# A change to a kernel

A Trainium2 kernel in raw Bass. Each change is traced through the code before it is run; then its result is given, and at the end why.

## The inputs

From the reference program:

~~~python
kernel_name = 'mk_conv_attn_hybrid_d4_conv_nchw128_r4_6cc230'
~~~

The reference program's inputs, by name, type and shape:

~~~text
x: float32 [32, 32, 16, 16]
L0_conv_g: float32 [32]
L0_conv_w_qkv: float32 [384, 32]
L0_conv_mem_kv: float32 [2, 4, 32, 4]
L0_conv_w_out: float32 [32, 128]
L0_conv_b_out: float32 [32]
L1_conv_weight_comp: float32 [32, 169]
L1_conv_kpe: float32 [1, 1, 51, 51]
L2_attn_v_matrix: float32 [4, 8, 1, 32, 32]
L2_attn_q_matrix: float32 [4, 8, 1, 32, 32]
L2_ffn_router_w: float32 [32, 8]
L2_ffn_router_b: float32 [8]
L2_ffn_expert_w: float32 [8, 32, 32]
L2_ffn_expert_b: float32 [8, 32]
L3_attn_Wq: float32 [32, 32]
L3_attn_bq: float32 [32]
L3_attn_Wk: float32 [32, 32]
L3_attn_bk: float32 [32]
L3_attn_Wv: float32 [32, 32]
L3_attn_bv: float32 [32]
L3_attn_Wu: float32 [32, 64]
L3_attn_bu: float32 [64]
L3_attn_pos_w: float32 [1023]
L3_attn_ln_gamma: float32 [64]
L3_attn_ln_beta: float32 [64]
L3_attn_Wf: float32 [64, 32]
L3_attn_bf: float32 [32]
L3_ffn_ffn_w1: float32 [33, 19, 32, 128]
L3_ffn_ffn_b1: float32 [33, 19, 128]
L3_ffn_ffn_w2: float32 [33, 19, 128, 32]
L3_ffn_ffn_b2: float32 [33, 19, 32]
L3_ffn_wq: float32 [33, 19, 32, 32]
L3_ffn_wk: float32 [33, 19, 32, 32]
L3_ffn_wv: float32 [33, 19, 32, 32]
L3_ffn_wo: float32 [33, 19, 32, 32]
L3_ffn_attn_mask: bool [33, 19]
L3_ffn_ffn_mask: bool [33, 19]
~~~

## The kernel

This version passes the check below. Parts that the changes do not touch are left out, as marked.

~~~python
import concourse.bass as bass
import numpy as np
from concourse import mybir
from contextlib import ExitStack
F32 = mybir.dt.float32
BF16 = mybir.dt.bfloat16
I32 = mybir.dt.int32
ALU = mybir.AluOpType
ACT = mybir.ActivationFunctionType
AXX = mybir.AxisListType.X
B, C, H, W = 32, 32, 16, 16
N = H * W
J, G = 4, 8
S = N // 128
COLS = G * N
CH = 512
NCH = COLS // CH
QN = 4
NQ = N // QN
HEADS, DH = 4, 32
MEM = 4
KS, CONV_P = 51, 13
R = H - 1
CLASSES = 9
# ... lines 25 to 27 left out
E = 8
AH, AHD = 4, 8
NB, NOPS, HID = 33, 19, 128
EARLY = 128 + 2 * 23 * W + 384 + C + MEM + 128 + B + 2 + CONV_P ** 2
LASTING = 3 * 128 + AH * 32 + 32 + E + J + E + 2 * C + 9 + 7 * 128 + J * E + NOPS + NB + 1
EPS_GN, EPS_T, EPS_A = 1e-5, 1e-5, 1e-3
class Mem:
    pass
def gather_squares(pe, m, bank, sq, g, first, final):
    for q in range(QN):
# ... lines 38 to 57 stand in the diff
    n = len(parts)
    mean_ready = sem(name + "_mean_ready")
    centred = sem(name + "_centred")
# ... lines 61 to 63 left out
    inverted = sem(name + "_inverted")
    spread = sem(name + "_spread")
    scaled = sem(name + "_scaled")
    shifted = sem(name + "_shifted")
    ps = m.ps
# ... lines 69 to 71 left out
    def run_pe(pe):
# ... lines 73 to 78 left out
        for k in range(NCH):
            pe.wait_ge(squared, n * (k + 1))
            for g in (2 * k, 2 * k + 1):
# ... lines 82 to 88 stand in the diff
            dve.wait_ge(mean_ready, k + 1)
            if ready:
                ready(dve, k)
            for i in range(n):
# ... lines 93 to 100 stand in the diff
    def run_act(act):
        for k in range(NCH):
            for i in range(n):
# ... lines 104 to 106 left out
        act.activation(m.rstd[:, NQ:2 * NQ], ps[:, NCH, 0:NQ], ACT.Sqrt, bias=eps,
# ... lines 108 to 115 left out
    norm = Mem()
    norm.pe, norm.dve, norm.act, norm.done = run_pe, run_dve, run_act, scaled
    norm.shifted = shifted
    return norm
def instance_norm(nc, m, sem, name, src, dst, src_loaded, beside_sp, first_act=None, beside_pool=None, then_act=None):
# ... lines 121 to 124 left out
    done = sem(name + "_done")
    with nc.Block() as block:
        @block.vector
        def _(dve):
# ... lines 129 to 136 left out
            dve.reciprocal(m.inv8[:, :], m.std8[:, :]).then_inc(inv, 1)
            dve.wait_ge(inv, 1)
            for g in range(G):
                c = slice(g * N, (g + 1) * N)
                dve.tensor_scalar(dst[:, c], src[:, c], m.bag[:, 2 * g:2 * g + 1], m.inv8[:, g:g + 1],
                                  ALU.subtract, ALU.mult).then_inc(done, 1)
# ... lines 143 to 157 left out
def linear_attention(nc, m, sem):
    ps = m.ps
# ... lines 160 to 162 left out
    xn = m.tmpA
    squared = sem("la_squared")
    norm2_ready = sem("la_norm2_ready")
# ... lines 166 to 171 stand in the diff
    wvq_made = sem("la_wvq_made")
    classes = sem("la_classes")
    kmax_ready = sem("la_kmax_ready")
# ... lines 175 to 212 left out
    def tile(t, u):
        g, s = divmod(u, S)
        return t[:, :, :].rearrange("p (j g) n -> p j g n", j=J)[:, :, g, s * 128:(s + 1) * 128]
    def by_head(t):
        return t.rearrange("p (j h) -> p j h", j=J)
    with nc.Block() as block:
        @block.tensor
        def _(pe):
            for k in range(NCH):
                pe.wait_ge(squared, k + 1)
# ... lines 223 to 229 stand in the diff
            def project(w):
                p, u = order[w]
                j, g = unit(u)
                rows = slice(32 * j, 32 * j + 32)
                bank_free(pe, w)
                if p == "k":
                    mm = pe.matmul(ps[:, w % 4, :], m.wqkv[rows, 128:256], xn[rows, g * N:(g + 2) * N],
# ... lines 237 to 262 left out
            for w in range(3 * UN + LAG):
# ... lines 264 to 267 left out
                if w == UN + 5:
                    pe.wait_ge(memexp_done, 1)
                    pe.wait_ge(kt_copied, UN)
                    pe.transpose(ps[:, 4, 0:128], m.em[:, :], m.ident[:, :]).then_inc(memt_ready, 1)
# ... lines 272 to 306 left out
        def _(dve):
            own = sem("la_dve")
            dve.tensor_reduce(m.small[:, 0:1], m.memk[:, :], AXX, ALU.max).then_inc(memmax_ready, 1)
            dve.tensor_scalar(m.gs[:, :], m.gcol[:, :], float(C) ** 0.5, None, ALU.mult).then_inc(own, 1)
            dve.wait_ge(own, 1)
            dve.tensor_scalar(m.wqkv[:, :], m.wqkv[:, :], m.gs[:, 0:1], None, ALU.mult).then_inc(w_scaled, 1)
# ... lines 313 to 322 stand in the diff
            for u in range(UN):
                j, g = unit(u)
                b = j * G + g
# ... lines 326 to 332 left out
            dve.tensor_tensor(m.em[:, :].rearrange("p (b m) -> p b m", m=MEM),
                              m.memk[:, None, :].broadcast_to([128, B, MEM]),
                              m.knegmax[:, :, None].broadcast_to([128, B, MEM]), ALU.add).then_inc(memshift_done, 1)
            def normalise(u):
# ... lines 337 to 339 left out
                dve.tensor_reduce(by_head(m.qsum[:, st]), q, AXX, ALU.add).then_inc(qsum_ready, 1)
                dve.wait_ge(qsum_ready, u + 1)
                dve.reciprocal(m.qinv[:, st], m.qsum[:, st]).then_inc(qinv_ready, 1)
# ... lines 343 to 355 left out
            dve.tensor_reduce(m.memsum[:, :], m.em[:, :].rearrange("p (b m) -> p b m", m=MEM), AXX,
                              ALU.add).then_inc(memsum, 1)
            dve.wait_ge(memsum, 1)
            dve.wait_ge(kexp_done, 2 * UN)
            dve.tensor_tensor(m.ksum[:, :], m.ksum[:, :], m.memsum[:, :], ALU.add).then_inc(memsum, 1)
            dve.wait_ge(memsum, 2)
            dve.reciprocal(m.ksum[:, :], m.ksum[:, :]).then_inc(memsum, 1)
# ... lines 363 to 365 left out
            for q in range(B // 4):
                dve.wait_ge(ctx_ready, q + 1)
                dve.tensor_tensor(m.ct[:, 4 * q:4 * q + 4, :], ps[:, q % 4, :].rearrange("p (b d) -> p b d", b=4),
                                  m.blkone[:, None, :].broadcast_to([128, 4, 128]), ALU.mult).then_inc(ctx_copied, 1)
            dve.wait_ge(memsum, 4)
            dve.wait_ge(w2_ready, 1)
            dve.tensor_tensor(m.w2[:, :, :], ps[:, 4:6, :].rearrange("p a (b c) -> p (a b) c", c=C),
                              m.ksum[:, :, None].broadcast_to([128, B, C]), ALU.mult).then_inc(w2_scaled, 1)
            for k in range(NCH):
                c = slice(k * CH, (k + 1) * CH)
                dve.wait_ge(out_ready, k + 1)
                dve.scalar_tensor_tensor(m.x[:, c], ps[:, k, :], m.bout[:, 0:1], m.x[:, c],
                                         ALU.add, ALU.add).then_inc(added, 1)
        @block.scalar
        def _(act):
# ... lines 381 to 384 left out
            act.activation(m.rstd[:, NQ:2 * NQ], ps[:, 4, 0:NQ], ACT.Sqrt).then_inc(norm_ready, 1)
            def copy_transposed(p, u):
                j, g = unit(u)
                b = j * G + g
                if p == 0:
                    act.wait_ge(kt_ready, u + 1)
                    act.activation(ekt[:, b:b + 2, :].rearrange("p b n -> p (b n)"), ps[:, 4 + u % 4, :],
                                   ACT.Copy).then_inc(kt_copied, 1)
                else:
                    act.wait_ge(qt_ready, u + 1)
                    act.activation(tile(qf, u), ps[:, 4 + u % 4, :].rearrange("p (j n) -> p j n", j=J),
                                   ACT.Copy).then_inc(qt_copied, 1)
# ... lines 397 to 408 left out
            for u in range(UN + 4):
                if u < UN:
# ... lines 411 to 413 left out
                    act.activation(tile(vt, u), ps[:, (UN + 2 * u + 1) % 4, :].rearrange("p (j n) -> p j n", j=J),
                                   ACT.Copy).then_inc(v_copied, 1)
                if u == 2:
                    act.wait_ge(memt_ready, 1)
                    act.activation(m.emt[:, :], ps[:, 4, 0:128], ACT.Copy).then_inc(memt_copied, 1)
# ... lines 419 to 421 left out
        def _(sp):
            sp.wait_ge(classes, CLASSES)
            sp.dma_start(m.scratch_w, m.wclass[:, :, :]).then_inc(m.classes_stored, 16)
# ... lines 425 to 432 left out
        def _(pool):
# ... lines 434 to 440 left out
            for q, (lo, hi) in enumerate(CLASS_SPANS):
                n = hi - lo + 1
                pool.tensor_copy(m.wclass[:, :, R - hi:R - lo + 1],
                                 wc[:, CLASS0:CLASS0 + CLASSES, CLASS0 + q:CLASS0 + q + 1]
                                 .broadcast_to([C, CLASSES, n])).then_inc(classes, 1)
            pool.tensor_tensor(m.memv_b[:, :, :], m.memv[:, None, :].broadcast_to([128, B, 128]),
                               m.memmask[:, :, None].broadcast_to([128, B, 128]), ALU.mult).then_inc(memv_masked, 1)
            for u in range(UN):
                q = tile(qt, u).rearrange("p j (h d) -> p j h d", h=HEADS)
                pool.wait_ge(qinv_ready, u + 1)
                pool.tensor_tensor(q, q, by_head(m.qinv[:, 16 * u:16 * u + 16]).unsqueeze(3)
                                   .broadcast_to([128, J, HEADS, DH]), ALU.mult).then_inc(qnorm_done, 1)
def peripheral_convolution(nc, m, sem, d):
    ps = m.ps
    zt = m.tmpA
    T = m.big
# ... lines 457 to 471 left out
    with nc.Block() as block:
# ... lines 473 to 525 left out
        def _(act):
            for q in range(NCH):
                act.wait_ge(yt_ready, q + 1)
                act.activation(zt[:, :].rearrange("p (s g x) -> p g s x", s=S, g=G)[:, 2 * q:2 * q + 2],
                               ps[:, q, :].rearrange("p (g s x) -> p g s x", g=2, s=S),
                               ACT.Copy).then_inc(yt_copied, 1)
            for w in range(0, NT, 2):
                y, s = divmod(w, S)
                act.wait_ge(t_ready, w + 1)
                act.activation(T[:, s, y, :], ps[:, w % 4, :], ACT.Copy).then_inc(t_copied_a, 1)
            for ci in range(C // 4):
                act.wait_ge(out_ready, ci + 1)
                act.activation(m.co[:, ci, :], ps[:, (4 + ci) % 8, 0:N],
                               ACT.Copy).then_inc(out_copied, 1)
        @block.vector
        def _(dve):
            dve.wait_ge(turned, 1)
            dve.tensor_copy(m.kmat[:, :, :].rearrange("p s n -> p (s n)"), ps[:, 4, :]).then_inc(turned_copied, 1)
            for w in range(1, NT, 2):
                y, s = divmod(w, S)
                dve.wait_ge(t_ready, w + 1)
                dve.tensor_copy(T[:, s, y, :], ps[:, w % 4, :]).then_inc(t_copied_v, 1)
# ... lines 548 to 551 left out
            for k in range(NCH):
                c = slice(k * CH, (k + 1) * CH)
                dve.tensor_tensor(m.x[:, c], m.x[:, c], m.tmpB[:, c], ALU.add).then_inc(added, 1)
def linear_transformer(nc, m, sem):
    ps = m.ps
    zt = m.tmpA
    HALVES = range(2)
    GH = G // 2
# ... lines 560 to 562 left out
    zt_copied = sem("lt_zt_copied")
# ... lines 564 to 584 left out
    def bank_rg(hf):
        return ps[:, 5 + 2 * hf, 0:GH * 32]
    def by_batch(t):
        return t.rearrange("p (g d) -> p g d", g=GH)
    def spread(dve, dst, src):
        return dve.tensor_tensor(dst.rearrange("p g (j c) -> p g j c", j=J),
                                 src.unsqueeze(2).broadcast_to([128, GH, J, 32]),
                                 m.blkone[:, :].rearrange("p (j c) -> p j c", j=J).unsqueeze(1)
                                 .broadcast_to([128, GH, J, 32]), ALU.mult)
    norm = token_norm(m, sem, "ln1", [m.x], [m.z], EPS_T, m.blkmean)
    with nc.Block() as block:
        @block.tensor
# ... lines 597 to 610 stand in the diff
                                   zt[:, t * 128:(t + 1) * 128], zt[:, t * 128:(t + 1) * 128],
                                   start=(s == 0), stop=(s == S - 1))
                if g % GH == GH - 1:
                    mm.then_inc(g_ready[g // GH], 1)
            for L in range(LAYERS):
                for hf in HALVES:
                    pe.wait_ge(g_masked[hf], L + 1)
                    for g in range(GH * hf, GH * hf + GH):
# ... lines 619 to 622 left out
                for hf in HALVES:
                    pe.wait_ge(p_copied[hf], GH // 2 * (L + 1))
# ... lines 625 to 661 left out
        def _(dve):
            norm.dve(dve)
            for hf in HALVES:
                dve.wait_ge(g_ready[hf], 1)
                dve.tensor_tensor(half(gbd, hf), by_batch(ps[:, 5 + 2 * hf, :]),
                                  m.blkone[:, None, :].broadcast_to([128, GH, 128]), ALU.mult).then_inc(g_masked[hf], 1)
            for L in range(LAYERS):
                for hf in HALVES:
# ... lines 670 to 672 left out
                    dve.scalar_tensor_tensor(half(m.amat, hf), by_batch(bank_mw(hf)), 1.0 / (N * ZHEADS),
                                             m.ident32[:, None, :].broadcast_to([128, GH, 32]),
                                             ALU.mult, ALU.add).then_inc(a_made[hf], 1)
                    dve.wait_ge(a_made[hf], L + 1)
                    spread(dve, half(abd, hf), half(m.amat, hf)).then_inc(abd_made[hf], 1)
                if L < LAYERS - 1:
                    for hf in HALVES:
                        dve.wait_ge(g_ready[hf], L + 2)
                        spread(dve, half(gbd, hf), by_batch(bank_rg(hf))).then_inc(g_masked[hf], 1)
            for hf in HALVES:
                dve.wait_ge(wt_copied[hf], LAYERS)
                spread(dve, half(abd, hf), half(m.wt, hf)).then_inc(wbd_made[hf], 1)
# ... lines 685 to 687 left out
            for k in range(NCH):
                c = slice(k * CH, (k + 1) * CH)
                dve.wait_ge(out_ready, k + 1)
                dve.tensor_tensor(m.x[:, c], m.x[:, c], ps[:, (2, 3, 4, 6)[k], :], ALU.add).then_inc(added, 1)
        @block.scalar
        def _(act):
# ... lines 694 to 700 stand in the diff
                    act.wait_ge(p_ready[hf], NCH // 2 * L + q % (NCH // 2) + 1)
                    act.activation(m.pmat[:, 2 * q:2 * q + 2, :].rearrange("p g d -> p (g d)"), ps[:, q, :],
                                   ACT.Copy).then_inc(p_copied[hf], 1)
                for hf in HALVES:
                    if L < LAYERS - 1:
                        act.wait_ge(r_ready[hf], L + 1)
                        act.activation(half(m.rmat, hf), by_batch(bank_rg(hf)), ACT.Copy).then_inc(r_copied[hf], 1)
                    act.wait_ge(wt_ready[hf], L + 1)
                    act.activation(half(m.wt, hf), by_batch(bank_mw(hf)), ACT.Copy).then_inc(wt_copied[hf], 1)
def mixture_of_experts(nc, m, sem):
    ps = m.ps
# ... lines 712 to 727 left out
    def lots(t):
        return t.rearrange("p (t e) -> p t e", e=E)
    norm = token_norm(m, sem, "ln2", [m.x], [m.z], EPS_T, m.blkmean)
    with nc.Block() as block:
        @block.tensor
        def _(pe):
# ... lines 734 to 741 stand in the diff
            gt_ps = ps[:, 1:3, :].rearrange("p a n -> p (a n)").bitcast(BF16)
            for t in range(G * S):
                mm = pe.transpose(gt_ps[:, t * 128:(t + 1) * 128], m.gparts[:, t, :, :].rearrange("p a e -> p (a e)"),
# ... lines 745 to 772 left out
        def _(sp):
            sp.wait_ge(norm.done, NCH)
# ... lines 775 to 777 left out
        def add(dve, k):
            c = slice(k * CH, (k + 1) * CH)
            dve.wait_ge(out_ready, 2 * (k + 1))
            dve.tensor_tensor(m.x[:, c], m.x[:, c], ps[:, 6 + k % 2, :], ALU.add).then_inc(added, 1)
        @block.vector
        def _(dve):
            norm.dve(dve)
            n = 0
            def step(ins):
                nonlocal n
                ins.then_inc(steps, 1)
                n += 1
                dve.wait_ge(steps, n)
            l, k, one, sel = (lots(t) for t in (m.lg, m.key, m.one1, m.sel2))
# ... lines 792 to 798 stand in the diff
            step(dve.scalar_tensor_tensor(k, l, 0.0, rank, ALU.is_ge, ALU.mult))
            step(dve.tensor_reduce(st[:, 1, :], k, AXX, ALU.max))
            step(dve.tensor_tensor(one, k, st[:, 1, :].unsqueeze(2).broadcast_to(bc), ALU.is_equal))
            step(dve.scalar_tensor_tensor(k, one, -3.0e38, l, ALU.mult, ALU.add))
            step(dve.tensor_reduce(st[:, 3, :], k, AXX, ALU.max))
            step(dve.tensor_tensor(k, k, st[:, 3, :].unsqueeze(2).broadcast_to(bc), ALU.is_ge))
            step(dve.tensor_tensor(k, k, rank, ALU.mult))
            step(dve.tensor_reduce(st[:, 1, :], k, AXX, ALU.max))
            step(dve.tensor_tensor(sel, k, st[:, 1, :].unsqueeze(2).broadcast_to(bc), ALU.is_equal))
            step(dve.tensor_tensor(sel, sel, one, ALU.add))
# ... lines 809 to 834 left out
        def _(act):
# ... lines 836 to 839 left out
            for h in range(2):
                act.wait_ge(gt_ready, h + 1)
                act.activation(m.gt[:, h * 1024:(h + 1) * 1024], gt_ps[:, h * 1024:(h + 1) * 1024],
                               ACT.Copy).then_inc(gt_copied, 1)
# ... lines 844 to 846 left out
def squared_attention(nc, m, sem):
    ps = m.ps
# ... lines 849 to 851 left out
    exact = [m.tmpB, m.rstd]
# ... lines 853 to 886 left out
    norm = token_norm(m, sem, "ln3", [m.x], [m.z], EPS_T, m.blkmean)
    with nc.Block() as block:
# ... lines 889 to 899 left out
        @block.tensor
        def _(pe):
            norm.pe(pe)
# ... lines 903 to 915 stand in the diff
            pe.wait_ge(silu_done, 2 * NCH)
            pe.wait_ge(v_done, NCH)
# ... lines 918 to 933 left out
            def scores(u):
# ... lines 935 to 941 left out
                for s in range(S):
                    for k in range(2):
                        rows = slice(64 * k, 64 * k + 64)
# ... lines 945 to 948 left out
            def values(u0):
# ... lines 950 to 953 left out
                for k in range(2):
                    for s in range(S):
                        for u in (u0, u0 + 1):
                            g, hp, j = order[u]
                            h = 2 * hp + k
                            at = 0 if s == 0 else N
# ... lines 960 to 978 left out
        def _(dve):
            norm.dve(dve)
            for x in range(2):
                for k in range(NCH):
# ... lines 983 to 985 left out
                    dve.tensor_tensor(exact[x][:, c], exact[x][:, c], m.qkparts[:, x, 0, c],
                                      ALU.subtract).then_inc(split, 1)
                    dve.wait_ge(split, n + 2 * k + 1)
                    dve.tensor_copy(m.qkparts[:, x, 1, c], exact[x][:, c]).then_inc(split, 1)
                for k in range(NCH):
                    c = slice(k * CH, (k + 1) * CH)
                    dve.wait_ge(split, n + 2 * k + 2)
                    dve.tensor_tensor(m.qkparts[:, x, 2, c], exact[x][:, c], m.qkparts[:, x, 1, c],
                                      ALU.subtract).then_inc(split, 1)
                if x == 0:
# ... lines 996 to 1002 stand in the diff
                dve.tensor_copy(m.pa[:, k * CH:(k + 1) * CH], ps[:, 4 + k, :]).then_inc(pos_copied, 1)
            for w in range(0, len(arrangement), 2):
# ... lines 1005 to 1024 left out
        def _(act):
            norm.act(act)
            for x in range(2):
# ... lines 1028 to 1034 stand in the diff
            for k in range(NCH):
                c = slice(k * CH, (k + 1) * CH)
                act.wait_ge(v_biased, k + 1)
                act.activation(vtok[:, c], vtok[:, c], ACT.Silu).then_inc(v_done, 1)
            for w in range(1, len(arrangement), 2):
                act.wait_ge(arranged_ready, w + 1)
                act.activation(arranged_to(w), ps[:, w % 4, :], ACT.Copy).then_inc(arranged[1], 1)
            def silu(u):
# ... lines 1043 to 1045 left out
                act.activation(a, a, ACT.Silu, scale=1.0 / AHD).then_inc(act_done, 1)
# ... lines 1047 to 1069 left out
    norm = token_norm(m, sem, "sa_norm", [m.sa, m.pa], [m.sa, m.pa], EPS_A, m.blkmean64, gamma)
# ... lines 1071 to 1075 left out
    both = ((1, m.pa), (0, m.sa))
    last_norm = token_norm(m, sem, "ln4", [m.x], [m.h], EPS_T, m.blkmean,
                           ready=lambda eng, k: eng.wait_ge(summed, NCH + k + 1))
    with nc.Block() as block:
# ... lines 1080 to 1089 stand in the diff
                for i, part in enumerate((m.sa, m.pa)):
                    mm = pe.matmul(ps[:, k, :], m.wfbd[:, i, :], part[:, k * CH:(k + 1) * CH],
                                   start=(i == 0), stop=(i == 1))
# ... lines 1093 to 1095 left out
        def _(dve):
            norm.dve(dve)
            for w, (i, part) in enumerate(both):
                for k in range(NCH):
# ... lines 1100 to 1106 stand in the diff
                dve.tensor_tensor(m.x[:, c], m.x[:, c], z[:, c], ALU.add).then_inc(summed, 1)
            for k in range(NCH):
# ... lines 1109 to 1111 left out
                dve.tensor_tensor(m.x[:, c], m.x[:, c], m.tmpB[:, c], ALU.add).then_inc(summed, 1)
            last_norm.dve(dve)
        @block.scalar
        def _(act):
            norm.act(act)
# ... lines 1117 to 1121 left out
def routed_blocks(nc, m, sem):
    ps = m.ps
# ... lines 1124 to 1134 left out
    loaded = sem("rb_loaded")
# ... lines 1136 to 1171 left out
    with nc.Block() as block:
        @block.sync
        def _(sp):
            regs = registers(sp, "sp")
            state(sp, go["sp"], regs)
            with sp.While(lambda: sp.snap(regs[0]) < NB):
                at = sp.snap(regs[0], min_val=0, max_val=NB - 1) * NOPS + sp.snap(regs[1], min_val=0, max_val=NOPS - 1)
                at = sp.snap(at, min_val=0, max_val=NB * NOPS - 1)
                def row(t):
                    return t[bass.ds(at, 1)]
                sp.dma_start(m.w1[:, :], row(m.d_w1).broadcast_to([J, C, HID])).then_inc(up_loaded, 16)
                sp.dma_start(m.wsm[:, :, :].rearrange("d k (j c) -> d k j c", j=J),
                             row(m.d_small)[0].rearrange("d (k c) -> d k c", k=4)[:, :, None, :]
                             .broadcast_to([C, 4, J, C])).then_inc(matrices, 16)
                sp.dma_start(m.w2f[:, :], row(m.d_w2)[0]).then_inc(loaded, 16)
                sp.dma_start(m.b1[:, :], row(m.d_b1)[0]).then_inc(loaded, 16)
                sp.dma_start(m.b2[:, :], row(m.d_b2).broadcast_to([J, C, 1])).then_inc(loaded, 16)
                state(sp, go["sp"], regs)
        @block.tensor
        def _(pe):
            regs = registers(pe, "pe")
            def probe():
                pe.wait_ge(settled, 1)
                pe.transpose(ps[0:1, 0, 0:C], h[0:C, 0:1], m.ident[0:C, 0:C]).then_inc(probed, 1)
                pe.sem_clear(settled)
            def attention():
# ... lines 1198 to 1211 left out
                def scores(u):
# ... lines 1213 to 1219 left out
                    for s in range(S):
                        for i in range(2):
                            rows = slice(32 * (2 * jp + i), 32 * (2 * jp + i) + 32)
# ... lines 1223 to 1226 left out
                def transposes(u):
# ... lines 1228 to 1233 left out
                    for i in range(2):
                        for s in range(S):
                            for ms in range(S):
                                at = (2 * i + s) * N + ms * 128
# ... lines 1238 to 1240 left out
                def values(u):
# ... lines 1242 to 1246 left out
                    for part in range(2):
                        for s in range(S):
                            t = 2 * g + s
                            for i in range(2):
                                j = 2 * jp + i
                                rows = slice(32 * j, 32 * j + 32)
# ... lines 1253 to 1271 left out
            def feed_forward():
                pe.wait_ge(up_loaded, 16)
                def up(w):
                    k, j = divmod(w, J)
                    rows = slice(32 * j, 32 * j + 32)
# ... lines 1277 to 1282 left out
                for k in range(NCH):
                    for w in range(J * (k + 1), min(J * (k + 2), J * NCH)):
                        up(w)
                    if k == 0:
                        pe.wait_ge(loaded, 16 * NLOAD)
# ... lines 1288 to 1310 left out
        def _(act):
            regs = registers(act, "act")
            def clear(loads=False):
# ... lines 1314 to 1316 left out
                if loads:
                    act.wait_ge(matrices, 16)
                    act.wait_ge(up_loaded, 16)
                    act.wait_ge(loaded, 16 * NLOAD)
# ... lines 1321 to 1323 left out
            def attention():
                for k in range(NCH):
                    act.wait_ge(u_ready, k + 1)
                    act.activation(ut[:, k * CH:(k + 1) * CH], ps[:, 4 + k, :], ACT.Copy).then_inc(u_copied, 1)
                def copy_transposed(u):
# ... lines 1329 to 1331 left out
                    act.activation(m.ext[:, u % 2, 0:2 * N], ps[:, 4, :], ACT.Copy).then_inc(t_copied_a, 1)
# ... lines 1333 to 1347 left out
                for k in range(NCH):
                    act.wait_ge(y_ready, k + 1)
                    act.activation(h[:, k * CH:(k + 1) * CH], ps[:, k, :], ACT.Copy).then_inc(y_copied, 1)
# ... lines 1351 to 1355 left out
            def feed_forward():
                act.wait_ge(loaded, 16 * NLOAD)
# ... lines 1358 to 1382 left out
        def _(dve):
            regs = registers(dve, "dve")
            def choose():
                n = 0
                def step(ins):
                    nonlocal n
                    ins.then_inc(ctl, 1)
                    n += 1
                    dve.wait_ge(ctl, n)
# ... lines 1392 to 1407 left out
                dve.tensor_reduce(sc[:, 3:4], m.cand[:, :], AXX, ALU.add).then_inc(ctl, 1)
                dve.tensor_scalar(m.lim[:, :], sc[:, 2:3], -1.0, None, ALU.add).then_inc(ctl, 1)
                dve.tensor_scalar(m.state[:, 0:1], sc[:, 2:3], -1.0, float(TOP), ALU.mult, ALU.add).then_inc(ctl, 1)
                dve.tensor_scalar(m.state[:, 1:2], sc[:, 1:2], -1.0, float(TOP), ALU.mult, ALU.add).then_inc(ctl, 1)
# ... lines 1412 to 1419 left out
            def attention():
# ... lines 1421 to 1432 left out
                def normalise(g):
                    dve.wait_ge(pv_ready, 2 * (g + 1))
                    dve.reciprocal(m.rd[:, g % 2, :], ps[:, 6 + g % 2, N:2 * N]).then_inc(inv_done, 1)
# ... lines 1436 to 1452 left out
            def feed_forward():
                dve.wait_ge(loaded, 16 * NLOAD)
# ... lines 1455 to 1476 left out
    with nc.Block() as block:
        @block.vector
        def _(dve):
            for k in range(NCH):
                c = slice(k * CH, (k + 1) * CH)
                dve.tensor_tensor(m.x[:, c], m.x[:, c], h[:, c], ALU.add).then_inc(added, 1)
# ... lines 1483 to 1490 left out
def place(nc, m, ctx):
    def sb(name, shape, dt=F32):
        return ctx.enter_context(nc.sbuf_tensor(name, shape, dt))
    m.ps = ctx.enter_context(nc.psum_tensor("ps", [128, 8, CH], F32))
    R_ = sb("R", [128, 4 * B * N])
    P_ = sb("P", [128, 2 * COLS])
    Q_ = sb("Q", [128, 2 * COLS])
# ... lines 1498 to 1500 left out
    m.tmpB, m.rstd = Q_[:, 0:COLS], Q_[:, COLS:2 * COLS]
    def view(at, names, dims, dt=F32, base=R_):
        size = 1
        for d in dims:
            size *= d
        t = base[:, at:at + (size // 2 if dt == BF16 else size)]
        if dt != F32:
            t = t.bitcast(dt)
        if len(dims) == 1:
            return t
        letters = "abcde"[:len(dims)]
        kw = {letters[i]: dims[i] for i in range(1, len(dims))}
        return t.rearrange(f"p ({' '.join(letters)}) -> p {' '.join(letters)}", **kw)
# ... lines 1514 to 1520 left out
    at = 2 * r
# ... lines 1522 to 1530 left out
    at = 3 * r + COLS + 1024
# ... lines 1532 to 1534 left out
    at = 0
# ... lines 1536 to 1558 left out
    def packed(t, dims_of):
        out, at = [], 0
        for dims in dims_of:
            out.append(view(at, "", dims, base=t))
            at += int(np.prod(dims))
        assert at == t.shape[1]
        return out
    m.early = sb("early", [128, EARLY])
# ... lines 1567 to 1569 left out
    m.lasting = sb("lasting", [128, LASTING])
    (m.ident, m.blkone, m.causal, m.headmask, m.ident32, m.rank, m.jmask, m.rb, m.ebrep, m.bv, m.gam,
     m.bet, m.bu, m.bf, m.bqk, m.wqkbd, m.wvbd, m.rwbd, m.wubd, m.wfbd, revop, revstep) = packed(
        m.lasting, [[128], [128], [128], [AH, 32], [32], [E], [J], [E], [C], [C], [2], [2], [2], [1], [2],
# ... lines 1574 to 1580 stand in the diff
    m.sele32 = view(3 * r + 7168, "", [E, 128])
    m.ones32 = sb("ones32", [128, 32])
    m.eps = sb("eps", [128, 2])
    m.gs = sb("gs", [128, 1])
    m.small = sb("small", [128, 4])
    m.bst = sb("bst", [128, 6 * G])
    m.bag = sb("bag", [128, 2 * G])
    m.std8 = sb("std8", [128, G])
    m.inv8 = sb("inv8", [128, G])
    m.kmax = sb("kmax", [128, B])
    m.knegmax = sb("knegmax", [128, B])
    m.ksum = sb("ksum", [128, B])
    m.memsum = sb("memsum", [128, B])
    m.em = m.blkmean
# ... lines 1595 to 1601 stand in the diff
    m.onehot = (view(3 * r + 3200 + 768, "", [23 * W], BF16), view(3 * r + 3200 + 768 + 192, "", [23 * W], BF16))
    m.kmat = view(2 * CH, "", [S, N], base=P_)
    m.ebpart = sb("ebpart", [128, 3, C], BF16)
    m.ebbd = sb("ebbd", [128, 3, 128], BF16)
    m.relt = sb("relt", [128, S, N])
    m.kmat_rev = m.relt
    m.wsm = view(COLS + 12 * N + 6 * CH + 2 * N + 1280, "", [4, 128])[0:C]
    m.w1 = view(0, "", [HID], base=m.early)
    m.w2f = view(128, "", [C], base=m.early)
    m.b1 = sb("b1", [128, 1])
    m.b2 = sb("b2", [128, 1])
# ... lines 1613 to 1632 left out
def load_first(nc, m, sem, d):
    x_loaded = [sem(f"ld_x_loaded_{k}") for k in range(NCH)]
    set_up = sem("ld_set_up")
    def start_sp(sp):
# ... lines 1637 to 1640 left out
        for s in range(S):
            for y in range(H // S):
                first = KS // 2 - R
                src = toeplitz_rows(d.kpe, (first + y + (S - 1 - s) * (H // S)) * KS + first, 1,
                                    (W, [[KS, H], [1, W]]))
                sp.dma_start(m.kmat_rev[16 * y:16 * y + 16, s, :].rearrange("p (y x) -> p y x", y=H),
                             src).then_inc(m.loaded_kpe, 16)
# ... lines 1648 to 1654 stand in the diff
    def set_values(pool):
        pool.memset(m.eps[:, 0:1], EPS_GN).then_inc(set_up, 1)
        pool.memset(m.eps[:, 1:2], EPS_A).then_inc(set_up, 1)
# ... lines 1658 to 1660 left out
def load_second(nc, m, sem, d):
    def start(sp):
        sp.dma_start(m.qv[:, :], d.qv).then_inc(m.loaded, 16)
        sp.dma_start(m.ew4[:, :, :], d.ew4).then_inc(m.loaded, 16)
        sp.dma_start(m.sele32[:, :, :], d.sele).then_inc(m.loaded, 16)
        sp.dma_start(m.masks[:, :, :], d.masks).then_inc(m.loaded, 16)
# ... lines 1667 to 1670 left out
    def first_parts(act):
        for s, t in enumerate((m.ol, m.orr)):
            act.activation(m.onehot[s][:, :], t[:, :], ACT.Copy).then_inc(cast, 1)
        act.wait_ge(m.loaded_classes, 16 * 16)
        for s in range(2):
            act.activation(m.bparts[s][:, 0, :], rest[s], ACT.Copy).then_inc(cast, 1)
    def second_parts(act):
        for s in range(2):
            act.wait_ge(left, s + 1)
            act.activation(m.bparts[s][:, 1, :], rest[s], ACT.Copy).then_inc(cast, 1)
# ... lines 1681 to 1689 left out
def prepare(dve, m, made):
    n = 0
    def step(ins):
        nonlocal n
        ins.then_inc(made, 1)
        n += 1
        dve.wait_ge(made, n)
    dve.wait_ge(m.loaded, 16 * 8)
# ... lines 1698 to 1715 left out
def conv_attn_hybrid(nc, d):
    m = Mem()
    with ExitStack() as ctx:
        def stages(*runs, last=False):
            sems = []
            with ExitStack() as own:
                def sem(name):
                    sems.append(own.enter_context(nc.semaphore(name)))
                    return sems[-1]
# ... lines 1725 to 1750 left out
        m.loaded = ctx.enter_context(nc.semaphore("loaded"))
# ... lines 1752 to 1758 left out
def constants():
# ... lines 1760 to 1762 left out
    out = {"ident": np.eye(128, dtype=f),
# ... lines 1764 to 1767 left out
           "ident32": (p[:, None] % 32 == np.arange(32)[None, :]).astype(f),
           "rank": np.broadcast_to(np.arange(E, 0, -1), (128, E)).astype(f),
           "revop": (64 - np.arange(NOPS))[None, :].astype(f),
           "revstep": (64 - np.arange(NB + 1))[None, :].astype(f)}
    part, j, e = p // 32, p // E % J, p % E
    live = part < 3
    out["jmask"] = (live[:, None] & (j[:, None] == np.arange(J))).astype(f)
    q = np.arange(2 * J)
    out["sele"] = (live[:, None, None] & (j[:, None, None] == q[None, :, None] // 2)
                   & (e[:, None, None] == 4 * (q[None, :, None] % 2) + p // C)).astype(f)
# ... lines 1778 to 1784 stand in the diff
    sel = np.zeros((3, AH, AHD, 2, 2, 2, 8, AHD), f)
    for x in range(2):
        for h in range(AH):
            for term, part_of in enumerate(terms[x]):
                sel[part_of, h, :, x, h // 2, h % 2, term, :] = np.eye(AHD)
    out["selqk"] = sel.reshape(96, 512)
    for name, first, lo in (("ol", 0, -R), ("orr", 1, -R + 8)):
        t = np.zeros((8, 16, 23, 16), f)
# ... lines 1793 to 1798 left out
def kernel(**inputs):
# ... lines 1800 to 1804 left out
    def tile(t):
        return np.tile(t, (J, 1))
# ... lines 1807 to 1811 left out
    def rows(t, n=128):
# ... lines 1813 to 1818 left out
    early = [c["exchange"], c["ol"], c["orr"], tile(a["L0_conv_w_qkv"].T), a["L0_conv_w_out"].T,
             a["L0_conv_mem_kv"][0].reshape(HEADS * DH, MEM),
             np.tile(a["L0_conv_mem_kv"][1].transpose(2, 0, 1).reshape(MEM, HEADS * DH), (B, 1)), c["memmask"],
             tile(a["L0_conv_g"].reshape(C, 1)), tile(a["L0_conv_b_out"].reshape(C, 1)),
             below(a["L1_conv_weight_comp"])]
    lasting = [c["ident"], c["blkone"], c["causal"], c["headmask"].reshape(128, -1), c["ident32"], c["rank"],
               c["jmask"], rows(a["L2_ffn_router_b"]), np.tile(eb, (128 // E, 1)), rows(a["L3_attn_bv"]),
# ... lines 1826 to 1860 left out
~~~

## The check

Each version is built for the chip and then run in the instruction-level simulator with its race detector on. The run must end, and the outputs must be finite and agree with the reference within bounds. A version can fail by a data race, a semaphore race, a deadlock, NaN or inf, wrong values, a read of memory that it has not written, or a refusal by the build. The simulator fills memory that was never written with NaN and refuses most reads of bytes that still belong to an earlier tile.

## Change 1, to the kernel above

~~~diff
--- before.py
+++ after.py
@@ -38,20 +38,18 @@
         mm = pe.matmul(m.ps[32 * q:32 * q + 32, bank, 0:NQ], m.gather[:, g, :],
                        sq[:, g * N + q * NQ:g * N + (q + 1) * NQ], start=first, stop=final)
     return mm
-SPREAD_SETS = ((0, 0, G // 2), (4, G // 2, G))
-BANKS_FREE = NCH // 2
 def spread_rows(pe, m, spread):
-    for bank, g0, g1 in SPREAD_SETS:
-        for g in range(g0, g1):
-            for q in range(QN):
-                mm = pe.matmul(m.ps[:, bank + q, (g - g0) * NQ:(g - g0 + 1) * NQ],
-                               m.scatter[32 * q:32 * q + 32, g, :], m.rstd[32 * q:32 * q + 32, 0:NQ],
-                               start=True, stop=True)
-        mm.then_inc(spread, 1)
+    for q in range(QN):
+        mm = pe.matmul(m.ps[:, q, :], m.scatter[32 * q:32 * q + 32, 0:128], m.rows[32 * q:32 * q + 32, :],
+                       start=True, stop=True)
+    mm.then_inc(spread, 1)
+def expand_rows(dve, m, inverted):
+    dve.wait_ge(inverted, 1)
+    return dve.tensor_tensor(m.rows[:, :].rearrange("p (g n) -> p g n", g=G),
+                             m.rstd[:, None, 0:NQ].broadcast_to([128, G, NQ]),
+                             m.scatter[:, 128:128 + G].unsqueeze(2).broadcast_to([128, G, NQ]), ALU.mult)
 def spread_chunk(m, k):
-    bank, g0, g1 = SPREAD_SETS[k // BANKS_FREE]
-    at = (2 * k - g0) * NQ
-    return m.ps[:, bank:bank + QN, at:at + 2 * NQ].rearrange("p q (g n) -> p g q n", g=2)
+    return m.ps[:, 0:QN, 2 * k * NQ:2 * (k + 1) * NQ].rearrange("p q (g n) -> p g q n", g=2)
 def by_quarter(t):
     return t.rearrange("p (g q n) -> p g q n", g=2, q=QN)
 def token_norm(m, sem, name, parts, outs, eps, mean_w, gamma=None, ready=None):
@@ -82,7 +80,7 @@
                 for i in range(n):
                     mm = gather_squares(pe, m, NCH, sq[i], g, g == 0 and i == 0, g == G - 1 and i == n - 1)
         mm.then_inc(var_ready, 1)
-        pe.wait_ge(inverted, 1)
+        pe.wait_ge(inverted, 2)
         spread_rows(pe, m, spread)
     def run_dve(dve):
         for k in range(NCH):
@@ -93,8 +91,9 @@
                 dve.tensor_tensor(ch(outs[i], k), ch(parts[i], k), ps[:, k, :], ALU.subtract).then_inc(centred, 1)
         dve.wait_ge(std_ready, 1)
         dve.reciprocal(m.rstd[:, 0:NQ], m.rstd[:, NQ:2 * NQ]).then_inc(inverted, 1)
+        expand_rows(dve, m, inverted).then_inc(inverted, 1)
         for k in range(NCH):
-            dve.wait_ge(spread, k // BANKS_FREE + 1)
+            dve.wait_ge(spread, 1)
             for i in range(n):
                 o = by_quarter(ch(outs[i], k))
                 dve.tensor_tensor(o, o, spread_chunk(m, k), ALU.mult).then_inc(scaled, 1)
@@ -166,6 +165,7 @@
     norm_ready = sem("la_norm_ready")
     inv_ready = sem("la_inv_ready")
     spread = sem("la_spread")
+    expanded = sem("la_expanded")
     w_scaled = sem("la_w_scaled")
     xn_ready = sem("la_xn_ready")
     proj_ready = sem("la_proj_ready")
@@ -223,7 +223,7 @@
                 for g in (2 * k, 2 * k + 1):
                     mm = gather_squares(pe, m, 4, m.tmpB, g, g == 0, g == G - 1)
             mm.then_inc(norm2_ready, 1)
-            pe.wait_ge(inv_ready, 2)
+            pe.wait_ge(expanded, 2)
             spread_rows(pe, m, spread)
             pe.wait_ge(w_scaled, 1)
             pe.wait_ge(xn_ready, NCH)
@@ -313,10 +313,11 @@
             dve.wait_ge(norm_ready, 1)
             dve.tensor_scalar(m.rstd[:, NQ:2 * NQ], m.rstd[:, NQ:2 * NQ], 1e-12, None, ALU.max).then_inc(inv_ready, 1)
             dve.wait_ge(inv_ready, 1)
-            dve.reciprocal(m.rstd[:, 0:NQ], m.rstd[:, NQ:2 * NQ]).then_inc(inv_ready, 1)
+            dve.reciprocal(m.rstd[:, 0:NQ], m.rstd[:, NQ:2 * NQ]).then_inc(expanded, 1)
+            expand_rows(dve, m, expanded).then_inc(expanded, 1)
             for k in range(NCH):
                 c = slice(k * CH, (k + 1) * CH)
-                dve.wait_ge(spread, k // BANKS_FREE + 1)
+                dve.wait_ge(spread, 1)
                 dve.tensor_tensor(by_quarter(xn[:, c]), by_quarter(m.z[:, c]), spread_chunk(m, k),
                                   ALU.mult).then_inc(xn_ready, 1)
             dve.wait_ge(memmax_ready, 1)
@@ -597,14 +598,14 @@
         def _(pe):
             norm.pe(pe)
             for q in range(NCH):
-                pe.wait_ge(norm.done, max(q + 1, BANKS_FREE))
+                pe.wait_ge(norm.done, q + 1)
                 for i in range(4):
                     t = 4 * q + i
-                    mm = pe.transpose(ps[:, q, i * 128:(i + 1) * 128], m.z[:, t * 128:(t + 1) * 128], m.ident[:, :])
+                    mm = pe.transpose(ps[:, 4 + q, i * 128:(i + 1) * 128], m.z[:, t * 128:(t + 1) * 128], m.ident[:, :])
                 mm.then_inc(zt_ready, 1)
             for g in range(G):
                 if g % 2 == 0:
-                    pe.wait_ge(zt_copied, g // 2 + 1)
+                    pe.wait_ge(zt_copied, 2 if g < GH else NCH)
                 for s in range(S):
                     t = 2 * g + s
                     mm = pe.matmul(ps[:, 5 + 2 * (g // GH), (g % GH) * 128:(g % GH) * 128 + 128],
@@ -694,7 +695,7 @@
             norm.act(act)
             for q in range(NCH):
                 act.wait_ge(zt_ready, q + 1)
-                act.activation(zt[:, q * CH:(q + 1) * CH], ps[:, q, :], ACT.Copy).then_inc(zt_copied, 1)
+                act.activation(zt[:, q * CH:(q + 1) * CH], ps[:, 4 + q, :], ACT.Copy).then_inc(zt_copied, 1)
             for L in range(LAYERS):
                 for q in range(NCH):
                     hf = q // (NCH // 2)
@@ -734,8 +735,8 @@
             norm.pe(pe)
             for t in range(G * S):
                 if t % 4 == 0:
-                    pe.wait_ge(norm.done, max(t // 4 + 1, BANKS_FREE))
-                mm = pe.matmul(ps[:, 0, t * 32:(t + 1) * 32], z[:, t * 128:(t + 1) * 128], m.rwbd[:, :],
+                    pe.wait_ge(norm.done, t // 4 + 1)
+                mm = pe.matmul(ps[:, 5, t * 32:(t + 1) * 32], z[:, t * 128:(t + 1) * 128], m.rwbd[:, :],
                                start=True, stop=True)
             mm.then_inc(logits_ready, 1)
             pe.wait_ge(parts_made, 4)
@@ -792,7 +793,7 @@
             bc = [128, NT, E]
             st = m.stat
             dve.wait_ge(logits_ready, 1)
-            step(dve.tensor_tensor(l, lots(ps[:, 0, :]), m.rb[:, None, :].broadcast_to(bc), ALU.add))
+            step(dve.tensor_tensor(l, lots(ps[:, 5, :]), m.rb[:, None, :].broadcast_to(bc), ALU.add))
             step(dve.tensor_reduce(st[:, 0, :], l, AXX, ALU.max))
             rank = m.rank[:, None, :].broadcast_to(bc)
             step(dve.tensor_tensor(l, l, st[:, 0, :].unsqueeze(2).broadcast_to(bc), ALU.subtract))
@@ -903,13 +904,15 @@
             for x in range(2):
                 for k in range(NCH):
                     if x == 0:
-                        pe.wait_ge(norm.done, max(k + 1, BANKS_FREE))
-                    pe.matmul(ps[:, NCH * x + k, :], m.wqkbd[:, x, :], z[:, k * CH:(k + 1) * CH],
+                        pe.wait_ge(norm.done, k + 1)
+                    elif k == 0:
+                        pe.wait_ge(norm.done, NCH)
+                    pe.matmul(ps[:, NCH * (1 - x) + k, :], m.wqkbd[:, x, :], z[:, k * CH:(k + 1) * CH],
                               start=True, stop=True).then_inc(projected, 1)
             for t in range(G * S):
                 if t % 4 == 0:
                     pe.wait_ge(silu_done, t // 4 + 1)
-                mm = pe.matmul(ps[:, t // 4, (t % 4) * 128:(t % 4) * 128 + 128], z[:, t * 128:(t + 1) * 128],
+                mm = pe.matmul(ps[:, 4 + t // 4, (t % 4) * 128:(t % 4) * 128 + 128], z[:, t * 128:(t + 1) * 128],
                                m.wvbd[:, :], start=True, stop=True)
                 if t % 4 == 3:
                     mm.then_inc(v_ready, 1)
@@ -996,7 +999,7 @@
                     for k in range(NCH):
                         dve.wait_ge(v_ready, k + 1)
                         dve.tensor_tensor(vtok[:, k * CH:(k + 1) * CH].rearrange("p (a d) -> p a d", d=32),
-                                          ps[:, k, :].rearrange("p (a d) -> p a d", d=32),
+                                          ps[:, 4 + k, :].rearrange("p (a d) -> p a d", d=32),
                                           m.bv[:, None, :].broadcast_to([128, 16, 32]), ALU.add).then_inc(v_biased, 1)
             for k in range(NCH):
                 dve.wait_ge(pos_ready, k + 1)
@@ -1028,7 +1031,7 @@
                 for k in range(NCH):
                     c = slice(k * CH, (k + 1) * CH)
                     act.wait_ge(projected, NCH * x + k + 1)
-                    act.activation(exact[x][:, c], ps[:, NCH * x + k, :], ACT.Silu,
+                    act.activation(exact[x][:, c], ps[:, NCH * (1 - x) + k, :], ACT.Silu,
                                    bias=m.bqk[:, x:x + 1]).then_inc(silu_done, 1)
                     act.wait_ge(silu_done, NCH * x + k + 1)
                     act.activation(m.qkparts[:, x, 0, c], exact[x][:, c], ACT.Copy).then_inc(cast_done, 1)
@@ -1080,10 +1083,11 @@
         @block.tensor
         def _(pe):
             norm.pe(pe)
-            for w, (i, _) in enumerate(both):
-                pe.wait_ge(norm.done, 2 * BANKS_FREE if w == 0 else 2 * NCH)
+            for i, _ in both:
                 for k in range(NCH):
-                    pe.matmul(ps[:, 4 * w + k, :], m.wubd[:, i, :], z[:, k * CH:(k + 1) * CH],
+                    if i == 0:
+                        pe.wait_ge(norm.done, 2 * NCH)
+                    pe.matmul(ps[:, 4 * i + k, :], m.wubd[:, i, :], z[:, k * CH:(k + 1) * CH],
                               start=True, stop=True).then_inc(u_ready, 1)
             for k in range(NCH):
                 pe.wait_ge(gated, NCH + k + 1)
@@ -1100,7 +1104,7 @@
                     c = slice(k * CH, (k + 1) * CH)
                     dve.wait_ge(norm.shifted, 2 * k + i + 1)
                     dve.wait_ge(u_ready, NCH * w + k + 1)
-                    dve.scalar_tensor_tensor(part[:, c], ps[:, 4 * w + k, :], m.bu[:, i:i + 1], part[:, c],
+                    dve.scalar_tensor_tensor(part[:, c], ps[:, 4 * i + k, :], m.bu[:, i:i + 1], part[:, c],
                                              ALU.add, ALU.mult).then_inc(gated, 1)
             for k in range(NCH):
                 c = slice(k * CH, (k + 1) * CH)
@@ -1574,7 +1578,8 @@
                     [2, 128], [128], [J * E], [2, 128], [2, 128], [NOPS], [NB + 1]])
     m.revop, m.revstep = revop[0:1], revstep[0:1]
     m.gather = sb("gather", [128, G, B])
-    m.scatter = sb("scatter", [128, G, 128])
+    m.scatter = sb("scatter", [128, 128 + G])
+    m.rows = m.rstd[:, 2 * NQ:2 * NQ + CH]
     m.identb = sb("identb", [128, 128], BF16)
     m.blkmean = sb("blkmean", [128, 128])
     m.blkmean64 = sb("blkmean64", [128, 128])
@@ -1595,7 +1600,7 @@
     m.emt = m.blkmean64
     m.qmax, m.qsum, m.qinv = (m.z[:, i * 256:(i + 1) * 256] for i in range(3))
     m.w2 = view(0, "", [B, C], base=P_)
-    m.wclass = view(COLS + 512, "", [CLASSES, 2 * R + 1], base=Q_)[0:C]
+    m.wclass = view(COLS + 640, "", [CLASSES, 2 * R + 1], base=Q_)[0:C]
     m.bl = view(3 * r, "", [C, W])
     m.br = view(3 * r + CH, "", [C, W])
     m.bparts = (view(0, "", [3, CH], BF16, base=P_), view(3 * r + 3200, "", [3, CH], BF16))
@@ -1648,7 +1653,7 @@
         sp.wait_ge(m.loaded, 16 * 4)
     def start_act(act):
         act.dma_start(m.gather[:, :, :], d.gather).then_inc(m.loaded, 16)
-        act.dma_start(m.scatter[:, :, :], d.scatter).then_inc(m.loaded, 16)
+        act.dma_start(m.scatter[:, :], d.scatter).then_inc(m.loaded, 16)
         act.dma_start(m.early[:, :], d.early).then_inc(m.loaded, 16)
         act.dma_start(m.lasting[:, :], d.lasting).then_inc(m.loaded, 16)
         act.wait_ge(set_up, 4)
@@ -1778,7 +1783,7 @@
     b = np.arange(B)
     own = (p[:, None] // C == b[None, :] % J)[:, None, :] & (b[None, None, :] // J == np.arange(G)[None, :, None])
     out["gather"] = own.astype(f)
-    out["scatter"] = np.tile(own.transpose(2, 1, 0), (QN, 1, 1)).astype(f)
+    out["scatter"] = np.tile(np.concatenate([own.any(axis=1).T, own.any(axis=0).T], axis=1), (QN, 1)).astype(f)
     out["headmask"] = np.broadcast_to(np.arange(32)[None, :] // AHD == np.arange(AH)[:, None],
                                       (128, AH, 32)).astype(f)
     terms = ((0, 0, 0, 1, 1, 2), (0, 1, 2, 0, 1, 0))
~~~

### Trace

1. The diff, in order.
- `spread_rows`: eight groups in two bank sets become four 512-column matmuls into banks 0-3, with one `spread` increment. `expand_rows` is new and builds `m.rows`. `spread_chunk` reads banks 0-3 only.
- `token_norm`: PE waits `inverted` for 2, DVE adds the expansion, and every chunk waits `spread` for 1.
- `linear_attention`: new semaphore `expanded`, with the same change.
- `linear_transformer`: transposes and their copies move to banks 4-7, and the `zt_copied` waits change.
- `mixture_of_experts`: logits move from bank 0 to bank 5.
- `squared_attention`: the projection halves swap, and v moves to banks 4-7.
- Gate stage: bank index `4 * i + k`, with the waits rearranged.
- `place`, load and constants: `scatter` becomes [128, 136], `rows` aliases `rstd` columns 128 to 639, and `wclass` moves by 128.

2. Arithmetic of the spread. `own` is [128, G, B]. `own.any(axis=1).T` is [32, 128], true where p//32 == b%4. `own.any(axis=0).T` is [32, 8], true where b//4 == g. Joined and tiled they form [128, 136], which matches the tile.
The expansion gives rows[32q+b, 64g+n] = rstd[32q+b, n] where b//4 == g, else 0. The matmul over 32 rows gives out[p, 64g+n] = rstd[32q + 4g + p//32, n], one term per sum. Chunk k=0 reads columns 0:128 (g 0,1), k=2 reads 256:384 (g 4,5) and k=3 reads 384:512 (g 6,7). The order `p g q n` matches `by_quarter`. Values are right.

3. Legality. Each output is 512 fp32 columns, exactly one 2 KiB bank. The four matmuls use row tiles 0, 32, 64 and 96. The Trainium skill's PSUM page says different row tiles may not write one bank at the same time; here row tile q writes only bank q. The one increment is on the last matmul, and the TensorE page says matmuls complete in program order. `expand_rows` takes two SBUF inputs starting at partition 0 and writes [128, 8, 64] into 512 columns. Legal.

4. Who fills the inputs before the first read? `rstd[:, 0:NQ]` is written on all 128 partitions, since `gather_squares` writes `32 * q:32 * q + 32` for four q. DVE is a new reader of `scatter`. The loads of gather, scatter, early and lasting each add 16 to `m.loaded`, and `sp.wait_ge(m.loaded, 16 * 4)` stands in the first stage, before its block ends. DVE in `linear_attention` already reads `m.gcol` on the same footing. Closed.

5. Semaphore counts. In `token_norm`, the reciprocal takes `inverted` to 1, `expand_rows` waits for 1, its increment makes 2, and PE waits for 2. The reciprocal-to-expansion read has its own wait. In `linear_attention`, max takes `inv_ready` to 1 and the wait for 1 follows; reciprocal takes `expanded` to 1, expansion waits for 1 and makes 2, and PE waits for 2. No printed wait for `inv_ready` 2 remains. One `spread` increment serves all four waits for 1. No deadlock.

6. Does `rows` share bytes with something live? It covers Q_ columns COLS+128 to COLS+639. Sqrt uses `rstd` 64 to 127 and the reciprocal 0 to 63. `wclass` would have begun at COLS+512, inside it; it now covers COLS+640 to COLS+918 (9*31 = 279), so the pool copies do not meet the expansion. Other Q_ tenants are in omitted lines 1498 to 1534 and cannot be judged. If squares lie in `rstd`, the expansion still follows `std_ready`, after the gather. In `squared_attention`, `exact[1]` is `m.rstd`; Act writes it only after `projected` 5, a matmul later on PE than the spread reads of `rows`. Closed.

7. Reuse of banks 0-3 inside the norm. The subtractions read means from banks 0-3. PE writes the spread after `inverted` 2, from DVE instructions behind all subtractions. Variance is in bank 4, which Act reads before `std_ready`. Afterwards banks 0-3 stay in use until the last `scaled`, because every chunk reads all four. Any early consumer must avoid them.

8. `linear_transformer`. Transpose q=0 waits `norm.done` 1 and writes bank 4, and q=3 waits 4 and writes bank 7. None is in 0-3. Act copies the same bank. Gram groups g=0..3 write bank 5, last holding transpose q=1, and read zt chunks 0 and 1: `zt_copied` 2 covers both. Groups 4..7 write bank 7 and wait for 4. The first p matmuls into 0-3 wait `g_masked`, which DVE makes after `norm.dve(dve)`, hence after all scaling. `bank_mw` is not printed. Its products follow `p_copied`, whose Act copies stand behind all four zt copies, so any of banks 4-7 is clear of them.

9. `mixture_of_experts`. Logits for t=0 wait for 1 and go to bank 5 columns 0:32; t=15 waits for 4 and ends at 512. DVE reads bank 5. `gt_ps` in banks 1 and 2 waits `parts_made` 4, after the logits are consumed and the scaling is done. Closed.

10. `squared_attention`. x=0 chunk k waits k+1 and writes bank 4+k. x=1 waits 4, then writes banks 0-3, when scaling is done. Act reads `NCH * (1 - x) + k`, which agrees. v for t=0..3 goes to bank 4 after `silu_done` 1, the first x=0 activation, which read bank 4; t=12..15 goes to bank 7 after 4. DVE reads `4 + k`. Do the later positional results collide with v in 4-7? Lines 918 to 933 are omitted, but `silu_done` 8 and `v_done` 4 precede them; `v_done` follows `v_biased`, so v has been read from every bank. The same waits free banks 0-3 for `w % 4`.

11. Gate stage. i=1 comes first and writes banks 4-7 without a wait on `norm.done`. Is that ordered? `norm.pe` ends behind `inverted` 2, so Act has read variance bank 4; the spread is in 0-3; and this norm writes `sa` and `pa`, not z. i=0 waits for 8, all scaling, then uses 0-3. DVE reads `4 * i + k` under `u_ready` 4w+k+1: 4+k for w=0, k for w=1. The output matmul into bank k waits `gated` 4+k+1, precisely the read of bank k at w=1. While DVE reads bank k+1, PE writes bank k. No collision. `last_norm` has its own semaphores; its second write of `rows` lies behind DVE's wait on the first `spread`.

12. Weighing. No printed access lacks order, and no count or value disagrees. The riskiest new access is PE writing banks 4-7 in the gate stage with no `norm.done` wait; `pe.wait_ge(inverted, 2)` closes it against the variance read, and `m.ps[:, 0:QN, ...]` keeps the scaling elsewhere. The remaining uncertainty is unseen tenants of Q_ beside `rows` and the moved `wclass`. The forecast is that the version passes.

Verdict before the run: it passes the check (chance of passing: 88 in 100).

### Result

The version passed the check. It also gave the right result on a Trainium2 chip.

## Why change 1 passed

A near version failed with a data race:

~~~text
RaceCondition: Single-core race (core 0)
WRITE(Q) without proper synchronization with prior op WRITE(Q) which is Pool instruction #12, but this WRITE is only synchronized with Pool instructions through #8.
Prior Instruction I-1119 :  PL TensorCopy out=[dt.float32@Q_set+2583:[[4096, 32], [31, 9], [1, 8]]] in=[dt.float32@early_set+1474:[[1615, 32], [13, 9], [0, 8]]]  update:S[la_classes]++1
Current Instruction I-663 : DVE TensorTensor wait:S[la_expanded]>=1 out=[dt.float32@Q_set+2176:[[4096, 128], [1, 512]]] in=[dt.float32@Q_set+2048:[[4096, 128], [0, 8], [1, 64]], dt.float32@scatter_set+128:[[136, 128], [1, 8], [0, 64]]] op=AluOpType.mult  update:S[la_expanded]++1
~~~

From that version to this one:

~~~diff
--- before.py
+++ after.py
@@ -606,5 +606,5 @@
             for g in range(G):
                 if g % 2 == 0:
-                    pe.wait_ge(zt_copied, max(g // 2 + 1, 2))
+                    pe.wait_ge(zt_copied, 2 if g < GH else NCH)
                 for s in range(S):
                     t = 2 * g + s
@@ -1601,5 +1601,5 @@
     m.qmax, m.qsum, m.qinv = (m.z[:, i * 256:(i + 1) * 256] for i in range(3))
     m.w2 = view(0, "", [B, C], base=P_)
-    m.wclass = view(COLS + 512, "", [CLASSES, 2 * R + 1], base=Q_)[0:C]
+    m.wclass = view(COLS + 640, "", [CLASSES, 2 * R + 1], base=Q_)[0:C]
     m.bl = view(3 * r, "", [C, W])
     m.br = view(3 * r + CH, "", [C, W])
~~~

The place most easily broken is the new buffer `m.rows = m.rstd[:, 2 * NQ:2 * NQ + CH]`. It lies in `Q_` at columns 2176 to 2687, since `m.rstd` begins at COLS = 2048. `wclass` also lives in `Q_`, and in `linear_attention` Pool fills it while DVE runs `expand_rows`, with no wait between them.

In the near version `COLS + 512` put `wclass` at 2560 to 2838. The message names exactly this pair: Pool's TensorCopy writing from `Q_set+2583` (2560 + 23) and DVE's TensorTensor writing 512 columns from `Q_set+2176`, waiting only on `la_expanded`. Pool's runs of eight columns, 31 apart, meet those 512 columns at 2583 to 2590, 2614 to 2621, 2645 to 2652 and 2676 to 2683. With `COLS + 640`, `wclass` begins at 2688, the first column after `rows`. Disjoint bytes of `Q_` need no order between these two writes. The message's rule is that unordered writes to shared bytes are refused.

The other differing line guards a second place, which no message names. At g = 4 the near line waits `zt_copied` for 3, yet that Gram matmul writes bank 7, where Act must still copy transpose q = 3. `2 if g < GH else NCH` waits for 4. Alone, the old wait would likely race; not run.

Elsewhere the spread occupies banks 0-3 until the last `scaled`, and the early consumers now write banks 4-7.

The trace in hindsight. Step 6 decided it: it set `rows` (COLS+128 to COLS+639) against the moved `wclass` (COLS+640 to COLS+918), saw that the old start COLS+512 fell inside, and closed the clash. The near run's message confirms that clash. Step 8 closed the bank 7 wait with the right counts, 2 and 4.

Step 6 left the other `Q_` tenants open, as lines are left out; the pass reports no conflict among them in the simulator. Steps 8, 9 and 10 lean partly on left-out lines for what follows the waits, and step 4 rests partly on the unprinted placing of `m.gcol` in `m.early`; the pass is consistent with all of them.

To carry over. When a change carves a new buffer out of a shared region, compare its column range with every other view there that another engine may write at the same time. When results move to other PSUM banks, recheck that each wait covers the copy out of the bank about to be overwritten.
